# A change to a kernel

A Trainium2 kernel in raw Bass. Each change is traced through the code before it is run; then its result is given, and at the end why.

## The inputs

From the reference program:

~~~python
kernel_name = 'mk_rec_standalone_d1_rec_r8_13c186'
_drawn_inputs = setup_inputs
def setup_inputs(seed: int=0):
    np.random.seed(seed)
    _w = jnp.asarray
    def _rec_inputs():
        import jax
        import jax.numpy as jnp
        _rk = jax.random.key(seed)
        r_x = jax.random.randint(jax.random.fold_in(_rk, 1), (512, 26, 8), 0, 125000, jnp.int32)
        return r_x
    r_x = _rec_inputs()
    def _L0_rec_setup():
        import jax, jax.numpy as jnp
        import numpy as np
        V = 125000
        D = 64
        F = 26
        L = 8
        B = 512
        IN_DIM = F * D
        HIDDENS = (1024, 1024, 512)
        key = jax.random.key(seed)
        ks = jax.random.split(key, 4 + 4 * len(HIDDENS))
        inp = {}
        inp['x'] = jax.random.randint(ks[0], (B, F, L), 0, V, dtype=jnp.int64)
        inp['emb_table'] = jax.random.normal(ks[1], (V, D), dtype=jnp.float32) * 0.01
        ki = 2
        for i, h in enumerate(HIDDENS):
            inp[f'w1_{i}'] = jax.random.normal(ks[ki], (IN_DIM, h), dtype=jnp.float32) * 0.02
            inp[f'b1_{i}'] = jnp.zeros((h,), dtype=jnp.float32)
            inp[f'w2_{i}'] = jax.random.normal(ks[ki + 1], (h, IN_DIM), dtype=jnp.float32) * 0.02
            inp[f'b2_{i}'] = jnp.zeros((IN_DIM,), dtype=jnp.float32)
            ki += 2
        inp['lin_w'] = jax.random.normal(ks[ki], (IN_DIM, 1), dtype=jnp.float32) * 0.02
        inp['lin_b'] = jnp.zeros((1,), dtype=jnp.float32)
        return inp
    _L0_rec_all = _L0_rec_setup()
    _L0_rec_in = {k: v for k, v in _L0_rec_all.items() if k in ('emb_table', 'w1_0', 'b1_0', 'w2_0', 'b2_0', 'w1_1', 'b1_1', 'w2_1', 'b2_1', 'w1_2', 'b1_2', 'w2_2', 'b2_2', 'lin_w', 'lin_b')}
    del _L0_rec_all
    return {'r_x': r_x, 'L0_rec_emb_table': _L0_rec_in['emb_table'], 'L0_rec_w1_0': _L0_rec_in['w1_0'], 'L0_rec_b1_0': _L0_rec_in['b1_0'], 'L0_rec_w2_0': _L0_rec_in['w2_0'], 'L0_rec_b2_0': _L0_rec_in['b2_0'], 'L0_rec_w1_1': _L0_rec_in['w1_1'], 'L0_rec_b1_1': _L0_rec_in['b1_1'], 'L0_rec_w2_1': _L0_rec_in['w2_1'], 'L0_rec_b2_1': _L0_rec_in['b2_1'], 'L0_rec_w1_2': _L0_rec_in['w1_2'], 'L0_rec_b1_2': _L0_rec_in['b1_2'], 'L0_rec_w2_2': _L0_rec_in['w2_2'], 'L0_rec_b2_2': _L0_rec_in['b2_2'], 'L0_rec_lin_w': _L0_rec_in['lin_w'], 'L0_rec_lin_b': _L0_rec_in['lin_b']}
def setup_inputs(seed=0):
    import zlib
    import numpy as np
    out = dict(_drawn_inputs(seed))
    spreads = {'L0_rec_b1_0': (0.0, 0.8),
     'L0_rec_b2_0': (0.0, 0.429),
     'L0_rec_b1_1': (0.0, 0.8),
     'L0_rec_b2_1': (0.0, 0.8),
     'L0_rec_b1_2': (0.0, 2.0),
     'L0_rec_b2_2': (0.0, 2.0)}
    factors = {'L0_rec_emb_table': 8.0,
     'L0_rec_w1_0': 8.0,
     'L0_rec_w2_0': 8.0,
     'L0_rec_w1_1': 8.0,
     'L0_rec_w1_2': 6.874,
     'L0_rec_w2_2': 3.453}
    for name, (base, spread) in spreads.items():
        noise = np.random.default_rng([zlib.crc32(name.encode()), seed]).standard_normal(out[name].shape)
        drawn = base * np.exp(spread * noise) if base else spread * noise
        out[name] = jnp.asarray(drawn.astype(out[name].dtype))
    for name, factor in factors.items():
        out[name] = (out[name] * factor).astype(out[name].dtype)
    return out
~~~

## The kernel

This version passes the check below.

~~~python
from contextlib import ExitStack
import concourse.bass as bass
from concourse import mybir
F32 = mybir.dt.float32
I32 = mybir.dt.int32
ALU = mybir.AluOpType
ACT = mybir.ActivationFunctionType
AX = mybir.AxisListType
P = 128
BATCH, FIELDS, LOOKUPS, DIM = 512, 26, 8, 64
IN_DIM = FIELDS * DIM
HIDDENS = (1024, 1024, 512)
LAYERS = len(HIDDENS)
FC = IN_DIM // P
FPC = P // DIM
HC = [h // P for h in HIDDENS]
QUADS = 4
QCHUNKS = FC // QUADS
REST = P // QUADS
QUAD = QCHUNKS * P + REST
TILES = [32, 128, 128, 128, 64, 32]
LAST = len(TILES) - 1
FIRST_ROW = [sum(TILES[:t]) for t in range(len(TILES))]
ASIDE = {(128, 64): [1, 2, 2, 2, 2], (64, 32): [1, 2, 3, 2, 2]}
REDUCED = {(32, 128): [0, 1, 1, 0], (128, 128): [0, 2, 2, 1], (128, 64): [1, 4, 4, 1], (64, 32): [1, 5, 4, 1]}
REDUCED_IN = [REDUCED[pair] for pair in zip(TILES, TILES[1:])] + [[0] * 4]
REDUCED_BEFORE = [0] + [sum(r) for r in REDUCED_IN[:-1]]
BAG_UNITS = [4, 4, 4, 1]
RING, LAST_RING = 64, 32
AREA = 16
LOADED_FIRST = 2 * FPC * LOOKUPS
SLOTS = 7
HEAD = 2
class Block:
    def __init__(self, first, width, base, chunks):
        self.first, self.width, self.base, self.chunks = first, width, base, chunks
class Tile:
    def __init__(self, t):
        self.t, self.m = t, TILES[t]
        self.side = P // self.m
        self.small = self.side > 1
        self.lookups = LOOKUPS // self.side
        self.columns = FPC * self.lookups
        self.last = t == LAST
        self.aside = sum(ASIDE.get((TILES[t - 1], self.m), [])) if t else 0
        self.bag_units = [1] * FC if self.small else BAG_UNITS
    def h_blocks(self, n):
        share = HIDDENS[n] // self.side
        if self.small and n == 0:
            return [Block(0, share, 0, share // P)]
        width = max(P, share // 2)
        return [Block(at, width, at // P, width // P) for at in range(0, share, width)]
    def f_blocks(self):
        quads = QUADS // self.side
        if quads > 1:
            return [Block(s * QUAD, QUAD, s * QCHUNKS, QCHUNKS) for s in range(quads)]
        return [Block(0, 2 * P, 0, 2), Block(2 * P, QUAD - 2 * P, 2, 1)]
    def rests(self):
        quads = QUADS // self.side
        return [(j, s * QUAD + QCHUNKS * P) for j in range(self.side) for s in range(quads)]
    def order(self, blocks, chunks):
        share = chunks // self.side
        return [(j * share + block.base + i, u) for u, block in enumerate(blocks)
                for j in range(self.side) for i in range(block.chunks)]
    def h_order(self, n):
        return self.order(self.h_blocks(n), HC[n])
    def f_order(self):
        return self.order(self.f_blocks(), FC - 1) + [(FC - 1, len(self.f_blocks()))]
    def bag_order(self):
        return list(enumerate(u for u, count in enumerate(self.bag_units) for _ in range(count)))
    def blocks_of(self, p):
        return self.f_blocks() if p % 2 else self.h_blocks(p // 2)
    def order_of(self, p):
        if p % 2:
            return self.h_order(p // 2)
        return self.f_order() if p else self.bag_order()
    def bankwise(self, p):
        if p % 2:
            return HC[p // 2] // 2 if self.side == 4 else 4
        return {1: 3, 2: 1, 4: 4 if p else 1}[self.side]
    def head(self, p):
        return HEAD if p and len(self.blocks_of(p - 1)) > 1 else 0
    def steps(self, p):
        count, blocks = len(self.order_of(p)), len(self.blocks_of(p))
        begin, head, whole = (0 if p else self.aside), self.head(p), count - self.bankwise(p)
        return ([(at, 0) for at in range(begin, head)]
                + [(at, s) for at in range(begin, whole) for s in range(1 if at < head else 0, blocks)]
                + [(at, s) for s in range(blocks) for at in range(max(begin, whole), count) if s or at >= head])
    def turns_at(self, p):
        whole = len(self.order_of(p)) - self.bankwise(p)
        return self.steps(p).index((whole + (self.bankwise(p) - 1) // 2, 1)) if len(self.blocks_of(p)) > 1 else None
    def aside_at(self, p):
        counts = [] if self.last or not ALL[self.t + 1].aside else ASIDE[self.m, TILES[self.t + 1]]
        if not p or not counts or not counts[p - 1]:
            return {}, {}
        done, count = sum(counts[:p - 1]), counts[p - 1]
        begin, end = self.head(p), len(self.steps(p)) - 2
        if p % 2 == 0:
            units = [u for _, u in self.order_of(p)]
            begin = self.steps(p).index((units.index(1), 0))
        if self.turns_at(p) is not None:
            end = min(end, self.turns_at(p))
        turned = {begin + (end - begin) * i // count: done + i for i in range(count)}
        multiplied = {begin + (end - begin) * (2 * i + 1) // (2 * count) + 1: done + i for i in range(count)}
        return turned, multiplied
ALL = [Tile(t) for t in range(len(TILES))]
def units_before(t, p=0):
    def of(tile, q):
        return len(tile.blocks_of(q)) + q % 2
    return sum(of(tile, q) for tile in ALL[:t] for q in range(2 * LAYERS)) + sum(of(ALL[t], q) for q in range(p))
def features_before(t, n=0):
    return sum(LAYERS * (len(tile.f_blocks()) + 1) for tile in ALL[:t]) + n * (len(ALL[t].f_blocks()) + 1)
def banks_before(t, p=0):
    return (sum(len(tile.blocks_of(q)) for tile in ALL[:t] for q in range(2 * LAYERS))
            + sum(len(ALL[t].blocks_of(q)) for q in range(p)))
def bag_units_before(t):
    return sum(len(tile.bag_units) for tile in ALL[:t])
class Chunk:
    def __init__(self, t, k, begin, index):
        self.t, self.k, self.begin, self.index = t, k, begin, index
        self.columns = ALL[t].columns
        self.after = 0
def lay_out_chunks():
    chunks, held, at = [], [0] * RING, 0
    index = 0
    for tile in ALL:
        if tile.last:
            at = 0
        for k in range(FC):
            limit = LAST_RING if tile.last else RING
            if at + tile.columns > limit:
                at = 0
            chunk = Chunk(tile.t, k, at, index)
            chunk.after = max(held[at:at + tile.columns])
            for c in range(at, at + tile.columns):
                held[c] = len(chunks) + 1
            chunks.append(chunk)
            at += tile.columns
            index += tile.columns
    return chunks, held
CHUNKS, HELD = lay_out_chunks()
COLUMNS = sum(c.columns for c in CHUNKS)
LANDINGS = 20
def landed(at):
    return sum(16 * CHUNKS[i].columns for i in range(at % LANDINGS, at + 1, LANDINGS))
def lay_out_slabs():
    uses = []
    for tile in ALL:
        for p in range(2 * LAYERS):
            order, last = tile.order_of(p), len(tile.blocks_of(p)) - 1
            multiplied = tile.aside_at(p)[1]
            for i, (at, s) in enumerate(tile.steps(p)):
                if p % 2 == 0 and s == last:
                    uses.append((tile.t, p // 2, order[at][0]))
                if i in multiplied:
                    uses.append((tile.t + 1, 0, multiplied[i]))
    return uses
USES = lay_out_slabs()
USE = {use: i for i, use in enumerate(USES)}
def lay_out_homes():
    areas = [SLOTS + a for a in range(RING // AREA)]
    w2 = SLOTS + len(areas)
    inner = USE[LAST, 1, ALL[LAST].f_order()[0][0]]
    ring = [(inner + i) % SLOTS for i in range(SLOTS)]
    ends = areas[LAST_RING // AREA:] + ring + areas[:LAST_RING // AREA]
    ends += [w2 + i for i in range(len(USES) - inner - len(ends))]
    return [i % SLOTS for i in range(inner)] + ends
HOMES = lay_out_homes()
def loads(i):
    return HOMES[:i + 1].count(HOMES[i])
def used_before(i):
    return max([at + 1 for at in range(i) if HOMES[at] == HOMES[i]], default=0)
IDENT, HALVES, QUARTERS = 0, P, P + P // 2
CONSTS = P + P // 2 + P // 4
B1 = [0, HC[0], HC[0] + HC[1]]
B2 = [sum(HC) + FC * n for n in range(3)]
LIN_W = sum(HC) + 3 * FC
PARAMS = LIN_W + FC
BIAS_ROWS = 2 * LAYERS * QUADS
def of_block(ap, tile, block):
    return ap.rearrange("p (j c) b -> p c j b", j=tile.side)[:, block.base:block.base + block.chunks]
def by_side(ap, tile, block):
    return ap[:, 0:block.chunks * P].rearrange("p (i j b) -> p i j b", i=block.chunks, j=tile.side)
def recommender(nc, idx_d, table_d, consts_d, params_d, biases_d, lin_b_d, w1_d, w2_d, out_d):
    with ExitStack() as ctx:
        def sb(name, shape, dt=F32):
            return ctx.enter_context(nc.sbuf_tensor(name, shape, dt))
        def sem(name):
            return ctx.enter_context(nc.semaphore(name))
        idx_all = sb("idx_all", [P, COLUMNS], I32)
        rows = sb("rows", [P, RING * DIM])
        bags = sb("bags", [P, FC, P])
        feats = [sb("feat0", [P, FC, P]), sb("feat1", [P, FC, P // 2])]
        hidden = sb("hidden", [P, max(HC), P])
        by_batch = sb("by_batch", [P, QUADS * QUAD])
        consts = sb("consts", [P, CONSTS])
        params = sb("params", [P, PARAMS])
        biases = sb("biases", [BIAS_ROWS, QUAD])
        lin_b = sb("lin_b", [1, 1])
        y = sb("y", [1, P])
        slots = [sb(f"slot{i}", [P, max(HIDDENS)]) for i in range(SLOTS)]
        w2 = [sb(f"w2_{n}_sb", [P, HC[n], IN_DIM]) for n in range(3)]
        ident = consts[:, IDENT:IDENT + P]
        sums = {2: consts[:, HALVES:HALVES + P // 2], 4: consts[:, QUARTERS:QUARTERS + P // 4]}
        places = []
        for tile in ALL:
            places.append(1 - places[-1] if tile.aside else 0)
        def feat_of(tile):
            return feats[places[tile.t]][:, :, 0:tile.m]
        def slab_at(slot, width):
            if slot < SLOTS:
                return slots[slot][:, 0:width]
            area = slot - SLOTS
            if area < RING // AREA:
                return rows[:, area * AREA * DIM:area * AREA * DIM + width]
            at = area - RING // AREA
            if at < 2:
                return w2[0][:, at, 0:width]
            at -= 2
            return w2[0][:, 2 + at // 3, at % 3 * 512:at % 3 * 512 + width]
        def bank(name):
            return ctx.enter_context(nc.psum_tensor(name, [P, 512], F32))
        acc = [bank(f"acc{i}") for i in range(QUADS)]
        first_acc = bank("first_acc")
        turned = [bank(f"turned{i}") for i in range(2)]
        lin_ps = bank("lin_ps")
        def sum_of(tile, p, s):
            return first_acc if tile.small and p == 0 else acc[s]
        def bag_bank(tile, u):
            return lin_ps if u < tile.aside else turned[u % 2]
        first_idx_in = sem("first_idx_in")
        idx_in = sem("idx_in")
        small_in = sem("small_in")
        w2_in = [sem(f"w2_{n}_in") for n in range(3)]
        slab_in = {slot: sem(f"slab_in{slot}") for slot in sorted(set(HOMES))}
        slabs_used = sem("slabs_used")
        rows_in = [sem(f"rows_in{i}") for i in range(LANDINGS)]
        rows_added = sem("rows_added")
        bags_turned = sem("bags_turned")
        bags_copied = sem("bags_copied")
        bank_done = sem("bank_done")
        bank_copied = sem("bank_copied")
        unit_turned = sem("unit_turned")
        unit_added = sem("unit_added")
        unit_ready = sem("unit_ready")
        lin_done = sem("lin_done")
        y_ready = sem("y_ready")
        stored = sem("stored")
        block = ctx.enter_context(nc.Block())
        @block.sync
        def _(sp):
            sp.dma_start(idx_all[:, 0:LOADED_FIRST], idx_d[:, 0:LOADED_FIRST]).then_inc(first_idx_in, 16)
            sp.dma_start(idx_all[:, LOADED_FIRST:], idx_d[:, LOADED_FIRST:]).then_inc(idx_in, 16)
            sp.dma_start(consts[:, :], consts_d).then_inc(small_in, 16)
            sp.dma_start(params[:, :], params_d).then_inc(small_in, 16)
            sp.dma_start(biases[:, :], biases_d).then_inc(small_in, 16)
            sp.dma_start(lin_b[:, :], lin_b_d).then_inc(small_in, 16)
            for i, (t, n, k) in enumerate(USES):
                slot, before = HOMES[i], used_before(i)
                if before:
                    sp.wait_ge(slabs_used, before)
                if SLOTS <= slot < SLOTS + RING // AREA:
                    area = (slot - SLOTS) * AREA
                    sp.wait_ge(rows_added, max(HELD[area:area + AREA]))
                elif slot >= SLOTS + RING // AREA and not before:
                    sp.wait_ge(bank_done, banks_before(LAST, 2))
                sp.dma_start(slab_at(slot, HIDDENS[n]), w1_d[n][k * P:(k + 1) * P, :]).then_inc(slab_in[slot], 16)
            sp.wait_ge(y_ready, len(TILES))
            sp.dma_start(out_d[:, FIRST_ROW[LAST]:BATCH], y[:, 0:TILES[LAST]]).then_inc(stored, 16)
            sp.wait_ge(stored, 16 * len(TILES))
        @block.gpsimd
        def _(pool):
            pool.wait_ge(first_idx_in, 16)
            for at, chunk in enumerate(CHUNKS):
                if chunk.index <= LOADED_FIRST < chunk.index + chunk.columns:
                    pool.wait_ge(idx_in, 16)
                if chunk.after:
                    pool.wait_ge(rows_added, chunk.after)
                for g in range(chunk.columns):
                    nc.gpsimd.indirect_dma_start(
                        rows[:, (chunk.begin + g) * DIM:(chunk.begin + g + 1) * DIM], None, table_d,
                        bass.IndirectOffsetOnAxis(ap=idx_all[:, chunk.index + g:chunk.index + g + 1], axis=0),
                    ).then_inc(rows_in[at % LANDINGS], 16)
        @block.vector
        def _(dve):
            def add_rows(t, k):
                at = t * FC + k
                chunk = CHUNKS[at]
                dve.wait_ge(rows_in[at % LANDINGS], landed(at))
                if t and k == 0:
                    dve.wait_ge(bags_turned, bag_units_before(t))
                gathered = rows[:, chunk.begin * DIM:(chunk.begin + chunk.columns) * DIM]
                nc.vector.tensor_reduce(
                    bags[:, k, :].rearrange("p (f d) -> p f d", f=FPC),
                    gathered.rearrange("p (f l d) -> p f d l", f=FPC, d=DIM),
                    AX.X, ALU.add).then_inc(rows_added, 1)
            def add_features(u, features, turned_ap):
                dve.wait_ge(unit_turned, u + 1)
                nc.vector.tensor_tensor(features, turned_ap, features, ALU.add).then_inc(unit_added, 1)
            for tile in ALL:
                t, m, feat = tile.t, tile.m, feat_of(tile)
                for k in range(REDUCED_BEFORE[t], FC):
                    add_rows(t, k)
                done = 0
                for n in range(LAYERS + 1):
                    for _ in range(REDUCED_IN[t][n]):
                        add_rows(t + 1, done)
                        done += 1
                    if n < LAYERS:
                        u = units_before(t, 2 * n + 1)
                        for b in tile.f_blocks():
                            add_features(u, of_block(feat[:, 0:FC - 1], tile, b), by_side(turned[u % 2], tile, b))
                            u += 1
                        add_features(u, feat[:, FC - 1], turned[u % 2][:, 0:m])
        @block.scalar
        def _(act):
            for n in range(LAYERS):
                act.dma_start(w2[n][:, :, :], w2_d[n].rearrange("(k p) n -> p k n", p=P)).then_inc(w2_in[n], 16)
            def copy_bags(tile, u):
                begin, count = sum(tile.bag_units[:u]), tile.bag_units[u]
                act.wait_ge(bags_turned, bag_units_before(tile.t) + u + 1)
                nc.scalar.activation(feat_of(tile)[:, begin:begin + count],
                                     bag_bank(tile, u)[:, 0:count * tile.m].rearrange("p (k b) -> p k b", k=count),
                                     ACT.Copy).then_inc(bags_copied, 1)
            def copy_bank(tile, p, s):
                b = tile.blocks_of(p)[s]
                act.wait_ge(bank_done, banks_before(tile.t, p) + s + 1)
                nc.scalar.activation(by_batch[:, b.first:b.first + b.width], sum_of(tile, p, s)[:, 0:b.width],
                                     ACT.Copy).then_inc(bank_copied, 1)
            def rectify_hidden(tile, n, s):
                b, u = tile.h_blocks(n)[s], units_before(tile.t, 2 * n) + s
                act.wait_ge(unit_turned, u + 1)
                if tile.small:
                    last = nc.scalar.activation(of_block(hidden[:, 0:HC[n], 0:tile.m], tile, b),
                                                by_side(turned[u % 2], tile, b), ACT.Relu)
                else:
                    for i in range(b.chunks):
                        at = B1[n] + b.base + i
                        last = nc.scalar.activation(hidden[:, b.base + i, :], turned[u % 2][:, i * P:(i + 1) * P],
                                                    ACT.Relu, bias=params[:, at:at + 1])
                last.then_inc(unit_ready, 1)
            def rectify_features(tile, n, s):
                feat, blocks = feat_of(tile), tile.f_blocks()
                act.wait_ge(unit_added, features_before(tile.t, n) + s + 1)
                if tile.small and s < len(blocks):
                    features = of_block(feat[:, 0:FC - 1], tile, blocks[s])
                    last = nc.scalar.activation(features, features, ACT.Relu)
                elif tile.small:
                    last = nc.scalar.activation(feat[:, FC - 1], feat[:, FC - 1], ACT.Relu)
                else:
                    for k in range(blocks[s].base, blocks[s].base + blocks[s].chunks) if s < len(blocks) else [FC - 1]:
                        last = nc.scalar.activation(feat[:, k], feat[:, k], ACT.Relu,
                                                    bias=params[:, B2[n] + k:B2[n] + k + 1])
                last.then_inc(unit_ready, 1)
            act.wait_ge(small_in, 64)
            for tile in ALL:
                t, m = tile.t, tile.m
                for u in range(tile.aside, len(tile.bag_units)):
                    copy_bags(tile, u)
                for p in range(2 * LAYERS):
                    n, blocks = p // 2, tile.blocks_of(p)
                    for k in sorted(tile.aside_at(p)[0].values()):
                        copy_bags(ALL[t + 1], k)
                    copy_first = tile.last and p == 2 * LAYERS - 1
                    for s in range(len(blocks) + 1):
                        if copy_first and s < len(blocks):
                            copy_bank(tile, p, s)
                        if s and p % 2:
                            rectify_features(tile, n, s - 1)
                        elif s:
                            rectify_hidden(tile, n, s - 1)
                        if not copy_first and s < len(blocks):
                            copy_bank(tile, p, s)
                    if p % 2:
                        rectify_features(tile, n, len(blocks))
                if t:
                    act.wait_ge(stored, 16 * t)
                act.wait_ge(lin_done, t + 1)
                nc.scalar.activation(y[:, 0:m], lin_ps[0:1, 0:m], ACT.Sigmoid,
                                     bias=lin_b[0:1, 0:1]).then_inc(y_ready, 1)
                if not tile.last:
                    act.wait_ge(y_ready, t + 1)
                    act.dma_start(out_d[:, FIRST_ROW[t]:FIRST_ROW[t] + m], y[:, 0:m]).then_inc(stored, 16)
        @block.tensor
        def _(pe):
            def turn_bags(tile, u):
                begin, count, m = sum(tile.bag_units[:u]), tile.bag_units[u], tile.m
                unit = bag_units_before(tile.t) + u
                pe.wait_ge(rows_added, tile.t * FC + begin + count)
                if u >= 2:
                    pe.wait_ge(bags_copied, unit - 1)
                for i in range(count):
                    out, bag = bag_bank(tile, u)[:, i * m:(i + 1) * m], bags[:, begin + i, :]
                    if tile.small:
                        last = nc.tensor.matmul(out, bag, sums[tile.side], start=True, stop=True)
                    else:
                        last = nc.tensor.transpose(out, bag, ident)
                last.then_inc(bags_turned, 1)
            def turn(tile, p, s):
                b, u = tile.blocks_of(p)[s], units_before(tile.t, p) + s
                pe.wait_ge(bank_copied, banks_before(tile.t, p) + s + 1)
                if u >= 2:
                    pe.wait_ge(unit_ready, u - 1)
                for i in range(b.chunks):
                    at = b.first + i * P
                    last = nc.tensor.transpose(turned[u % 2][:, i * P:(i + 1) * P], by_batch[:, at:at + P], ident)
                last.then_inc(unit_turned, 1)
            def turn_rest(tile, p):
                m, u = tile.m, units_before(tile.t, p) + len(tile.blocks_of(p))
                pe.wait_ge(unit_ready, u - 1)
                for q, (j, rest) in enumerate(tile.rests()):
                    last = nc.tensor.matmul(turned[u % 2][q * REST:(q + 1) * REST, 0:m], by_batch[:, rest:rest + REST],
                                            ident[:, j * m:(j + 1) * m], start=True, stop=True)
                last.then_inc(unit_turned, 1)
            def add_bias(tile, p, s):
                n, b, m = p // 2, tile.blocks_of(p)[s], tile.m
                quad = QUAD if p % 2 else HIDDENS[n] // QUADS
                for j in range(tile.side):
                    at = j * QUADS // tile.side * quad + b.first
                    for column in range(0, b.width, quad):
                        row = (0 if p % 2 else LAYERS * QUADS) + n * QUADS + (at + column) // quad
                        width, first = min(b.width, quad), (at + column) % quad
                        last = nc.tensor.matmul(sum_of(tile, p, s)[j * m:(j + 1) * m, column:column + width],
                                                ident[0:BIAS_ROWS, row:row + 1].to_broadcast([BIAS_ROWS, m]),
                                                biases[:, first:first + width], start=column == 0, stop=False)
                return last
            def first_step(tile, k, stop):
                use, share = USE[tile.t, 0, k], HIDDENS[0] // tile.side
                slab = slab_at(HOMES[use], HIDDENS[0])
                pe.wait_ge(bags_copied, bag_units_before(tile.t) + k + 1)
                pe.wait_ge(slab_in[HOMES[use]], 16 * loads(use))
                for j in range(tile.side):
                    last = nc.tensor.matmul(first_acc[j * tile.m:(j + 1) * tile.m, 0:share], feat_of(tile)[:, k],
                                            slab[:, j * share:(j + 1) * share], start=False, stop=stop)
                return last
            def product(tile, p):
                t, m, n, side = tile.t, tile.m, p // 2, tile.side
                order, blocks, steps = tile.order_of(p), tile.blocks_of(p), tile.steps(p)
                head, turns_at = tile.head(p), tile.turns_at(p)
                turned_at, multiplied_at = tile.aside_at(p)
                source = hidden[:, :, 0:m] if p % 2 else feat_of(tile)
                share = (IN_DIM if p % 2 else HIDDENS[n]) // side
                before, ends = len(blocks) - 1, len(order) - 1
                def arrive(at):
                    k, unit = order[at]
                    if at == 0 or unit != order[at - 1][1]:
                        if p == 0:
                            if tile.last or unit == 0:
                                turn_bags(tile, unit)
                            if not tile.last and unit + 1 < len(tile.bag_units):
                                turn_bags(tile, unit + 1)
                            pe.wait_ge(bags_copied, bag_units_before(t) + unit + 1)
                        else:
                            if p % 2 == 0 and unit == 1:
                                turn_rest(tile, p - 1)
                            pe.wait_ge(unit_ready, units_before(t, p - 1) + unit + 1)
                    if p % 2 == 0:
                        use = USE[t, n, k]
                        pe.wait_ge(slab_in[HOMES[use]], 16 * loads(use))
                def step(at, s):
                    k = order[at][0]
                    weights = w2[n][:, k, :] if p % 2 else slab_at(HOMES[USE[t, n, k]], HIDDENS[n])
                    for j in range(side):
                        column = j * share + blocks[s].first
                        last = nc.tensor.matmul(acc[s][j * m:(j + 1) * m, 0:blocks[s].width], source[:, k],
                                                weights[:, column:column + blocks[s].width],
                                                start=at == 0 and not tile.small, stop=at == ends)
                        if p % 2 and at == s == j == 0 and not tile.small:
                            last.then_inc(slabs_used, 1)
                    return last
                if tile.small and head:
                    begun = add_bias(tile, p, 0)
                    if p % 2:
                        begun.then_inc(slabs_used, 1)
                for i, (at, s) in enumerate(steps):
                    if i == head:
                        if p:
                            turn(tile, p - 1, len(tile.blocks_of(p - 1)) - 1)
                        if tile.small:
                            for later in range(1 if head else 0, len(blocks)):
                                begun = add_bias(tile, p, later)
                                if p % 2 and later == 0:
                                    begun.then_inc(slabs_used, 1)
                    if s == 0:
                        arrive(at)
                    last = step(at, s)
                    if at == ends:
                        last.then_inc(bank_done, 1)
                    elif p % 2 == 0 and s == before:
                        last.then_inc(slabs_used, 1)
                    if i in multiplied_at:
                        first_step(ALL[t + 1], multiplied_at[i], False).then_inc(slabs_used, 1)
                    if i in turned_at:
                        turn_aside(ALL[t + 1], turned_at[i])
                    if i == turns_at:
                        turn(tile, p, 0)
                    elif turns_at is not None and s > 1 and at - (len(order) - tile.bankwise(p)) == (
                            tile.bankwise(p) - 1) // 2:
                        turn(tile, p, s - 1)
            def turn_aside(tile, k):
                if k == 0:
                    pe.wait_ge(y_ready, tile.t - 1)
                    add_bias(tile, 0, 0)
                turn_bags(tile, k)
            def first_product(tile):
                if not tile.aside:
                    add_bias(tile, 0, 0)
                for k in range(tile.aside, FC):
                    if k in (tile.aside, FC - 1):
                        turn_bags(tile, k)
                    if k + 1 < FC - 1:
                        turn_bags(tile, k + 1)
                    last = first_step(tile, k, k == FC - 1)
                    last.then_inc(*((slabs_used, 1) if k < FC - 1 else (bank_done, 1)))
            pe.wait_ge(small_in, 64)
            for n in range(LAYERS):
                pe.wait_ge(w2_in[n], 16)
            for tile in ALL:
                t, m = tile.t, tile.m
                for p in range(2 * LAYERS):
                    if tile.small and p == 0:
                        first_product(tile)
                    else:
                        product(tile, p)
                blocks = tile.f_blocks()
                turn(tile, 2 * LAYERS - 1, len(blocks) - 1)
                if t:
                    pe.wait_ge(y_ready, t)
                for at, (k, unit) in enumerate(tile.f_order()):
                    if unit == 1 and tile.f_order()[at - 1][1] == 0:
                        turn_rest(tile, 2 * LAYERS - 1)
                    pe.wait_ge(unit_ready, units_before(t, 2 * LAYERS - 1) + unit + 1)
                    last = nc.tensor.matmul(lin_ps[0:1, 0:m], params[:, LIN_W + k:LIN_W + k + 1], feat_of(tile)[:, k],
                                            start=at == 0, stop=at == FC - 1)
                last.then_inc(lin_done, 1)
def kernel(**inputs):
    import numpy as np
    import concourse.bacc as bacc
    from concourse.bass_utils import run_bass_kernel_spmd
    def given(name):
        return np.ascontiguousarray(inputs["L0_rec_" + name])
    x = np.asarray(inputs["r_x"])
    def by_partition(tile):
        part = x[FIRST_ROW[tile.t]:FIRST_ROW[tile.t] + tile.m]
        part = part.reshape(tile.m, FIELDS, tile.side, tile.lookups).transpose(2, 0, 1, 3)
        return part.reshape(P, FIELDS * tile.lookups)
    idx = np.ascontiguousarray(np.concatenate([by_partition(tile) for tile in ALL], axis=1))
    consts = np.zeros((P, CONSTS), np.float32)
    consts[:, IDENT:IDENT + P] = np.eye(P)
    consts[:, HALVES:HALVES + P // 2] = np.tile(np.eye(P // 2), (2, 1))
    consts[:, QUARTERS:QUARTERS + P // 4] = np.tile(np.eye(P // 4), (4, 1))
    def on_partitions(a):
        return a.reshape(-1, P).T
    params = np.ascontiguousarray(np.concatenate(
        [on_partitions(given(f"b1_{n}")) for n in range(3)] + [on_partitions(given(f"b2_{n}")) for n in range(3)]
        + [on_partitions(given("lin_w"))], axis=1))
    def quads(w):
        rows = w.shape[0]
        whole = w[:, :QUADS * QCHUNKS * P].reshape(rows, QUADS, QCHUNKS * P)
        rest = w[:, QUADS * QCHUNKS * P:].reshape(rows, QUADS, REST)
        return np.ascontiguousarray(np.concatenate([whole, rest], axis=2).reshape(rows, IN_DIM))
    biases = np.zeros((BIAS_ROWS, QUAD), np.float32)
    for n in range(3):
        biases[n * QUADS:(n + 1) * QUADS] = quads(given(f"b2_{n}").reshape(1, IN_DIM)).reshape(QUADS, QUAD)
        row = (LAYERS + n) * QUADS
        biases[row:row + QUADS, 0:HIDDENS[n] // QUADS] = given(f"b1_{n}").reshape(QUADS, HIDDENS[n] // QUADS)
    arrays = {"idx": idx, "table": given("emb_table"), "consts_in": consts, "params_in": params, "biases_in": biases,
              "lin_b_in": given("lin_b").reshape(1, 1)}
    for n in range(3):
        arrays[f"w1_{n}"] = given(f"w1_{n}")
        arrays[f"w2_{n}"] = quads(given(f"w2_{n}"))
    nc = bacc.Bacc("TRN2", target_bir_lowering=False, num_devices=1)
    d = {name: nc.dram_tensor(name, a.shape, mybir.dt.from_np(a.dtype), kind="ExternalInput").ap()
         for name, a in arrays.items()}
    out = nc.dram_tensor("out", (1, BATCH), F32, kind="ExternalOutput").ap()
    recommender(nc, d["idx"], d["table"], d["consts_in"], d["params_in"], d["biases_in"], d["lin_b_in"],
                [d[f"w1_{n}"] for n in range(3)], [d[f"w2_{n}"] for n in range(3)], out)
    r = run_bass_kernel_spmd(nc, [arrays], core_ids=[0])
    return r.results[0]["out"].reshape(BATCH, 1)
~~~

## The check

Each version is built for the chip and then run in the instruction-level simulator with its race detector on. The run must end, and the outputs must be finite and agree with the reference within bounds. A version can fail by a data race, a semaphore race, a deadlock, NaN or inf, wrong values, a read of memory that it has not written, or a refusal by the build. The simulator fills memory that was never written with NaN and refuses most reads of bytes that still belong to an earlier tile.

## Change 1, to the kernel above

~~~diff
--- before.py
+++ after.py
@@ -18,11 +18,12 @@
 QCHUNKS = FC // QUADS
 REST = P // QUADS
 QUAD = QCHUNKS * P + REST
-TILES = [32, 128, 128, 128, 64, 32]
+TILES = [128, 128, 64, 64, 32, 32, 32, 32]
 LAST = len(TILES) - 1
 FIRST_ROW = [sum(TILES[:t]) for t in range(len(TILES))]
-ASIDE = {(128, 64): [1, 2, 2, 2, 2], (64, 32): [1, 2, 3, 2, 2]}
-REDUCED = {(32, 128): [0, 1, 1, 0], (128, 128): [0, 2, 2, 1], (128, 64): [1, 4, 4, 1], (64, 32): [1, 5, 4, 1]}
+ASIDE = {(128, 64): [1, 2, 2, 2, 2], (64, 64): [1, 1, 2, 1, 2], (64, 32): [1, 3, 3, 2, 2], (32, 32): [1, 2, 2, 2, 1]}
+REDUCED = {(128, 128): [0, 2, 2, 1], (128, 64): [1, 4, 4, 1], (64, 64): [1, 3, 3, 1], (64, 32): [1, 6, 4, 1],
+           (32, 32): [1, 4, 3, 1]}
 REDUCED_IN = [REDUCED[pair] for pair in zip(TILES, TILES[1:])] + [[0] * 4]
 REDUCED_BEFORE = [0] + [sum(r) for r in REDUCED_IN[:-1]]
 BAG_UNITS = [4, 4, 4, 1]
@@ -176,7 +177,7 @@
 B2 = [sum(HC) + FC * n for n in range(3)]
 LIN_W = sum(HC) + 3 * FC
 PARAMS = LIN_W + FC
-BIAS_ROWS = 2 * LAYERS * QUADS
+BIAS_ROWS = LAYERS * QUADS
 def of_block(ap, tile, block):
     return ap.rearrange("p (j c) b -> p c j b", j=tile.side)[:, block.base:block.base + block.chunks]
 def by_side(ap, tile, block):
@@ -195,7 +196,7 @@
         by_batch = sb("by_batch", [P, QUADS * QUAD])
         consts = sb("consts", [P, CONSTS])
         params = sb("params", [P, PARAMS])
-        biases = sb("biases", [BIAS_ROWS, QUAD])
+        biases = sb("biases", [BIAS_ROWS, max(HIDDENS) // QUADS])
         lin_b = sb("lin_b", [1, 1])
         y = sb("y", [1, P])
         slots = [sb(f"slot{i}", [P, max(HIDDENS)]) for i in range(SLOTS)]
@@ -297,6 +298,7 @@
             def add_features(u, features, turned_ap):
                 dve.wait_ge(unit_turned, u + 1)
                 nc.vector.tensor_tensor(features, turned_ap, features, ALU.add).then_inc(unit_added, 1)
+            dve.wait_ge(small_in, 64)
             for tile in ALL:
                 t, m, feat = tile.t, tile.m, feat_of(tile)
                 for k in range(REDUCED_BEFORE[t], FC):
@@ -306,6 +308,10 @@
                     for _ in range(REDUCED_IN[t][n]):
                         add_rows(t + 1, done)
                         done += 1
+                    if n < LAYERS and tile.last:
+                        dve.wait_ge(bank_done, banks_before(t, 2 * n + 1))
+                        bias = params[:, B2[n]:B2[n] + FC].unsqueeze(2).to_broadcast([P, FC, m])
+                        nc.vector.tensor_tensor(feat, feat, bias, ALU.add)
                     if n < LAYERS:
                         u = units_before(t, 2 * n + 1)
                         for b in tile.f_blocks():
@@ -330,27 +336,28 @@
             def rectify_hidden(tile, n, s):
                 b, u = tile.h_blocks(n)[s], units_before(tile.t, 2 * n) + s
                 act.wait_ge(unit_turned, u + 1)
-                if tile.small:
+                if tile.last:
                     last = nc.scalar.activation(of_block(hidden[:, 0:HC[n], 0:tile.m], tile, b),
                                                 by_side(turned[u % 2], tile, b), ACT.Relu)
                 else:
-                    for i in range(b.chunks):
-                        at = B1[n] + b.base + i
-                        last = nc.scalar.activation(hidden[:, b.base + i, :], turned[u % 2][:, i * P:(i + 1) * P],
-                                                    ACT.Relu, bias=params[:, at:at + 1])
+                    for i, (k, _) in enumerate(tile.order([b], HC[n])):
+                        column = (i % b.chunks * tile.side + i // b.chunks) * tile.m
+                        last = nc.scalar.activation(hidden[:, k, 0:tile.m], turned[u % 2][:, column:column + tile.m],
+                                                    ACT.Relu, bias=params[:, B1[n] + k:B1[n] + k + 1])
                 last.then_inc(unit_ready, 1)
             def rectify_features(tile, n, s):
                 feat, blocks = feat_of(tile), tile.f_blocks()
                 act.wait_ge(unit_added, features_before(tile.t, n) + s + 1)
-                if tile.small and s < len(blocks):
+                if tile.last and s < len(blocks):
                     features = of_block(feat[:, 0:FC - 1], tile, blocks[s])
                     last = nc.scalar.activation(features, features, ACT.Relu)
-                elif tile.small:
+                elif tile.last:
                     last = nc.scalar.activation(feat[:, FC - 1], feat[:, FC - 1], ACT.Relu)
                 else:
-                    for k in range(blocks[s].base, blocks[s].base + blocks[s].chunks) if s < len(blocks) else [FC - 1]:
-                        last = nc.scalar.activation(feat[:, k], feat[:, k], ACT.Relu,
-                                                    bias=params[:, B2[n] + k:B2[n] + k + 1])
+                    for k, unit in tile.f_order():
+                        if unit == s:
+                            last = nc.scalar.activation(feat[:, k], feat[:, k], ACT.Relu,
+                                                        bias=params[:, B2[n] + k:B2[n] + k + 1])
                 last.then_inc(unit_ready, 1)
             act.wait_ge(small_in, 64)
             for tile in ALL:
@@ -412,18 +419,13 @@
                     last = nc.tensor.matmul(turned[u % 2][q * REST:(q + 1) * REST, 0:m], by_batch[:, rest:rest + REST],
                                             ident[:, j * m:(j + 1) * m], start=True, stop=True)
                 last.then_inc(unit_turned, 1)
-            def add_bias(tile, p, s):
-                n, b, m = p // 2, tile.blocks_of(p)[s], tile.m
-                quad = QUAD if p % 2 else HIDDENS[n] // QUADS
+            def add_bias(tile, n, s):
+                b, m, quad = tile.h_blocks(n)[s], tile.m, HIDDENS[n] // QUADS
                 for j in range(tile.side):
-                    at = j * QUADS // tile.side * quad + b.first
-                    for column in range(0, b.width, quad):
-                        row = (0 if p % 2 else LAYERS * QUADS) + n * QUADS + (at + column) // quad
-                        width, first = min(b.width, quad), (at + column) % quad
-                        last = nc.tensor.matmul(sum_of(tile, p, s)[j * m:(j + 1) * m, column:column + width],
-                                                ident[0:BIAS_ROWS, row:row + 1].to_broadcast([BIAS_ROWS, m]),
-                                                biases[:, first:first + width], start=column == 0, stop=False)
-                return last
+                    row = n * QUADS + j
+                    nc.tensor.matmul(sum_of(tile, 2 * n, s)[j * m:(j + 1) * m, 0:b.width],
+                                     ident[0:BIAS_ROWS, row:row + 1].to_broadcast([BIAS_ROWS, m]),
+                                     biases[:, b.first:b.first + b.width], start=True, stop=False)
             def first_step(tile, k, stop):
                 use, share = USE[tile.t, 0, k], HIDDENS[0] // tile.side
                 slab = slab_at(HOMES[use], HIDDENS[0])
@@ -431,7 +433,8 @@
                 pe.wait_ge(slab_in[HOMES[use]], 16 * loads(use))
                 for j in range(tile.side):
                     last = nc.tensor.matmul(first_acc[j * tile.m:(j + 1) * tile.m, 0:share], feat_of(tile)[:, k],
-                                            slab[:, j * share:(j + 1) * share], start=False, stop=stop)
+                                            slab[:, j * share:(j + 1) * share],
+                                            start=k == 0 and not tile.last, stop=stop)
                 return last
             def product(tile, p):
                 t, m, n, side = tile.t, tile.m, p // 2, tile.side
@@ -441,6 +444,7 @@
                 source = hidden[:, :, 0:m] if p % 2 else feat_of(tile)
                 share = (IN_DIM if p % 2 else HIDDENS[n]) // side
                 before, ends = len(blocks) - 1, len(order) - 1
+                biased = tile.last and p % 2 == 0
                 def arrive(at):
                     k, unit = order[at]
                     if at == 0 or unit != order[at - 1][1]:
@@ -464,23 +468,19 @@
                         column = j * share + blocks[s].first
                         last = nc.tensor.matmul(acc[s][j * m:(j + 1) * m, 0:blocks[s].width], source[:, k],
                                                 weights[:, column:column + blocks[s].width],
-                                                start=at == 0 and not tile.small, stop=at == ends)
-                        if p % 2 and at == s == j == 0 and not tile.small:
+                                                start=at == 0 and not biased, stop=at == ends)
+                        if p % 2 and at == s == j == 0:
                             last.then_inc(slabs_used, 1)
                     return last
-                if tile.small and head:
-                    begun = add_bias(tile, p, 0)
-                    if p % 2:
-                        begun.then_inc(slabs_used, 1)
+                if biased and head:
+                    add_bias(tile, n, 0)
                 for i, (at, s) in enumerate(steps):
                     if i == head:
                         if p:
                             turn(tile, p - 1, len(tile.blocks_of(p - 1)) - 1)
-                        if tile.small:
+                        if biased:
                             for later in range(1 if head else 0, len(blocks)):
-                                begun = add_bias(tile, p, later)
-                                if p % 2 and later == 0:
-                                    begun.then_inc(slabs_used, 1)
+                                add_bias(tile, n, later)
                     if s == 0:
                         arrive(at)
                     last = step(at, s)
@@ -500,10 +500,11 @@
             def turn_aside(tile, k):
                 if k == 0:
                     pe.wait_ge(y_ready, tile.t - 1)
-                    add_bias(tile, 0, 0)
+                    if tile.last:
+                        add_bias(tile, 0, 0)
                 turn_bags(tile, k)
             def first_product(tile):
-                if not tile.aside:
+                if tile.last and not tile.aside:
                     add_bias(tile, 0, 0)
                 for k in range(tile.aside, FC):
                     if k in (tile.aside, FC - 1):
@@ -559,11 +560,9 @@
         whole = w[:, :QUADS * QCHUNKS * P].reshape(rows, QUADS, QCHUNKS * P)
         rest = w[:, QUADS * QCHUNKS * P:].reshape(rows, QUADS, REST)
         return np.ascontiguousarray(np.concatenate([whole, rest], axis=2).reshape(rows, IN_DIM))
-    biases = np.zeros((BIAS_ROWS, QUAD), np.float32)
+    biases = np.zeros((BIAS_ROWS, max(HIDDENS) // QUADS), np.float32)
     for n in range(3):
-        biases[n * QUADS:(n + 1) * QUADS] = quads(given(f"b2_{n}").reshape(1, IN_DIM)).reshape(QUADS, QUAD)
-        row = (LAYERS + n) * QUADS
-        biases[row:row + QUADS, 0:HIDDENS[n] // QUADS] = given(f"b1_{n}").reshape(QUADS, HIDDENS[n] // QUADS)
+        biases[n * QUADS:(n + 1) * QUADS, 0:HIDDENS[n] // QUADS] = given(f"b1_{n}").reshape(QUADS, -1)
     arrays = {"idx": idx, "table": given("emb_table"), "consts_in": consts, "params_in": params, "biases_in": biases,
               "lin_b_in": given("lin_b").reshape(1, 1)}
     for n in range(3):
~~~

### Trace

1. Hunks in order.
- `TILES` becomes eight tiles; `ASIDE` and `REDUCED` gain the pairs (64,64) and (32,32), and (64,32) changes.
- `BIAS_ROWS` drops to 12; `biases` becomes 256 columns wide.
- Vector: waits `small_in`; on the last tile it waits `bank_done` and adds the b2 bias in place into `feat`, with no `then_inc`.
- Scalar: per-chunk bias in `rectify_hidden` and `rectify_features` on all tiles but the last.
- Tensor: `add_bias` handles b1 only and the last tile only; `start=` flags change; `slabs_used` moves to the first matmul of each odd product.
- Host: `biases` is repacked.

2. Tiles and places. The sizes sum to 512. The asides are 0, 0, 9, 7, 11, 8, 8, 8, so the places are 0, 0, 1, 0, 1, 0, 1, 0. `feat1` is 64 wide and holds only tiles of 64 or 32. Index columns: 2*208 + 2*104 + 4*52 = 832, the same total as before. `LOADED_FIRST` = 32 covers chunks 0 and 1, and chunk 2 (index 32) meets the `idx_in` wait. `biases` shrinks, so space is not at issue.

3. Do the new `ASIDE` counts turn a bag before its predecessor left `lin_ps`? The multiply of bag k waits for its copy, so each turn must follow the multiply before it.
- (32,32), p=1: 16 steps, end 13; turn 0, multiply 7.
- p=2: begin 16, end 23; turns 16, 19; multiplies 18, 22.
- p=3: begin 2, end 13; turns 2, 7; multiplies 5, 11.
- p=4: 13 steps, begin 8, end 11; turns 8, 9; multiplies 9, 11. At i=9 the code tests `multiplied_at` before `turned_at`, so the order holds.
- p=5: turn 0, multiply 4.
- (64,64), p=5: begin 2, end 5; turns 2, 3; multiplies 3, 5.
- (64,32), p=2: turns 12, 16, 20; multiplies 15, 19, 23. p=3: turns 2, 5, 9; multiplies 4, 8, 12.

No dictionary key collides.

4. Can the vector queue starve those turns? For (32,32), `REDUCED` gives 1, 5, 8 sums before the three feature stages, against 1, 5, 8 bags turned by p=1, 3, 5. For (64,64): 1, 4, 7 against 1, 4, 7. For (64,32): 1, 7, 11 against 1, 7, 11. (128,64) is unchanged at 1, 5, 9 against 1, 5, 9. Each is just enough, so no cycle arises.

5. Gather semaphores. With 20 landings, chunk at+20 must not be issued before chunk at is added. Four-column chunks fill the ring with 16. At the last tile `at = 0`: tile 6 ends at column 12, so chunk 91 waits for 89 sums, and chunk 94 (column 12) waits for chunk 75, which is 76 sums. The required numbers are 72 and 75. Chunks from 99 on wait for their own tile. Completions cannot be mistaken.

6. Slab accounting. `USES` follows the steps. The last step of an even product increments `bank_done`, and its slab is credited by `if p % 2 and at == s == j == 0`, now for every tile. That matmul comes first in odd products, before any aside multiply. The last 26 uses are placed as 11 in areas and slots and 15 in `w2[0]`; the highest index is 2 + 12//3 = 6, inside 8. Widths of 1024 go only to the first two of those. This closes.

7. Accumulation start. Does `start` for side j clear another side's partial sum? Side 2 writes partitions 0-63 and 64-127, side 4 one quadrant each. The Trainium skill's PSUM page limits the clear to the bank and the quadrants written. `first_step` starts at k == 0, except on the last tile, where `add_bias` writes first with `start=True`. `first_acc` of the preceding tile is already copied, since `turn(tile, 0, 0)` waits `bank_copied` before the aside work of p=1.

8. Bias values. Last tile: quad 256 equals share 256 for n=0 and 1, and 128 equals 128 for n=2; row `n * QUADS + j` matches the host rows. In `rectify_hidden`, for side 2 and 4 chunks, i=5 gives k = 4+1 and column (1*2+1)*64, which matches `(i j b)` in `by_side`. For side 1 it reduces to i*128. `f_order` gives each feature k its unit, and the final chunk has unit `len(blocks)`. Values agree.

9. The new vector write. `dve.wait_ge(bank_done, banks_before(t, 2 * n + 1))` lets the add run after the even product has finished reading `feat`. Product completion also covers the earlier scalar writes through `unit_ready` or `bags_copied`. `params` is covered by `small_in`. The broadcast view is [128, 13, 32], matching `feat`. The accesses before this instruction are therefore ordered.

10. What orders the accesses after it? `nc.vector.tensor_tensor(feat, feat, bias, ALU.add)` has no increment. The next vector instruction for n=0 is `add_features`, which reads and rewrites `feat[:, 0:FC - 1]` in place. Its only wait is `dve.wait_ge(unit_turned, u + 1)`. That increment comes from a tensor-engine transpose waiting on `bank_copied`, fed by product 1, which reads `hidden`. Nothing in that chain depends on the bias add. No vector instruction stands between. The Trainium skill's VectorE page says the drain after each op does not make a same-engine read after write safe, and that AWS's compiler treats such a pair as needing a semaphore. The same pair recurs for n=1 and n=2.

11. Could long elapsed time close it? On the clock, product 1 takes longer than the add, so the values would probably be right. A detector that works from semaphore edges sees no edge, however. Elsewhere `feat` passes between writers through `unit_added`, `unit_ready` and `bank_done`, so the printed kernel supplies no comparable unguarded vector-to-vector pair.

12. Weighing. Slots, asides, landings, starts and bias layout all hold. The one open place is the last tile's bias add followed by `add_features` on the same bytes of `feat0`, read after write with no semaphore. Expected is a data race report there. The remaining doubt is whether the detector accepts one engine's program order as sufficient, in which case the version would pass with correct values.

Verdict before the run: it fails with a data race (chance of passing: 42 in 100).

### Result

The version failed with a data race.

~~~text
RaceCondition: Single-core race (core 0)
READ(feat0) without proper synchronization with prior op WRITE(feat0) which is DVE instruction #180, but this READ is only synchronized with DVE instructions through #179.
Prior Instruction I-3647 : DVE TensorTensor wait:S[bank_done]>=89 out=[dt.float32@feat0_set:[[1664, 128], [128, 13], [1, 32]]] in=[dt.float32@feat0_set:[[1664, 128], [128, 13], [1, 32]], dt.float32@params_set+20:[[72, 128], [1, 13], [0, 32]]] op=AluOpType.add 
Current Instruction I-3649 : DVE TensorTensor wait:S[unit_turned]>=111 out=[dt.float32@feat0_set:[[1664, 128], [128, 2], [384, 4], [1, 32]]] in=[dt.float32@turned0_set:[[512, 128], [1, 256]], dt.float32@feat0_set:[[1664, 128], [128, 2], [384, 4], [1, 32]]] op=AluOpType.add  update:S[unit_added]++1
~~~

## Trying a fix

Step 10 found this fault. I-3647 is the bias add, DVE instruction #180, which updates no semaphore. I-3649 is `add_features`, which reads `feat0` behind `unit_turned` >= 111 alone, so it is synchronized only through #179. The add needs its own completion count, waited for in every layer.

~~~diff
--- before.py
+++ after.py
@@ -241,4 +241,5 @@
         bags_copied = sem("bags_copied")
         bank_done = sem("bank_done")
+        bias_added = sem("bias_added")
         bank_copied = sem("bank_copied")
         unit_turned = sem("unit_turned")
@@ -312,5 +313,6 @@
                         dve.wait_ge(bank_done, banks_before(t, 2 * n + 1))
                         bias = params[:, B2[n]:B2[n] + FC].unsqueeze(2).to_broadcast([P, FC, m])
-                        nc.vector.tensor_tensor(feat, feat, bias, ALU.add)
+                        nc.vector.tensor_tensor(feat, feat, bias, ALU.add).then_inc(bias_added, 1)
+                        dve.wait_ge(bias_added, n + 1)
                     if n < LAYERS:
                         u = units_before(t, 2 * n + 1)
~~~

The bias add runs once per layer on the last tile only, so the counts reach 1, 2 and 3 and each wait of n + 1 is met by the instruction before it. All three feature additions then follow a completed write, and `unit_added` carries that order to the scalar engine. No deadlock arises and one semaphore is cheap. The remaining risk is a second fault hidden in the new tiling or start flags, which the trace found sound. Chance of passing: 88 in 100.

The patched version passed the check.

The run confirms that counting the bias add and waiting for the count closes the reported race in the simulator; the patched version was not run on a chip. The patch cures the fault. It keeps the change whole and gives up only an overlap of the bias add with the feature additions on the same bytes, which the data never allowed. No other printed place needs the same mend, since the one pair of lines serves all three layers of the last tile.

## Why change 1 failed

The deciding rule is that a VectorE read after a VectorE write of the same bytes needs a wait or an explicit drain, since the DRAIN after each op is no fence; the Trainium skill's VectorE page states that this DRAIN does not make the read safe. Before the change, the b2 bias of the last tile entered through `add_bias` on the tensor engine, so no vector write to the same bytes of `feat` stood directly ahead of `add_features`.

Harm on a chip is unclear (not run). The stale reads on that page were measured on consecutive ops with no semaphore between them. Here the two ops are consecutive in the vector queue too, but the second waits for `unit_turned`, and a hidden-to-feature product and its transposes usually fill the gap.

The trace in hindsight. Step 10 decided it, and step 9 had rightly cleared the accesses before the bias add. The recounted figures hold: asides 0, 0, 9, 7, 11, 8, 8, 8; the ring waits of 89 and 76 sums; 11 plus 15 slab homes. The result settles the doubt of steps 11 and 12: the detector does not accept one engine's program order for this pair. The pass of the patched version, which leaves tiles, asides, starts and bias layout alone, bears out the closings of steps 3 to 8 in the simulator. Step 11's view that the values would probably be right rests on timing and stays not run.

To carry over. When a change adds a VectorE write ahead of another VectorE instruction that reads the same bytes, trace whether a wait between the two, or on the second one, descends from the first one's completion, directly or through other engines, or whether an explicit drain stands between them; a wait on another engine's work that does not descend from the first one's completion orders nothing between the two.
